# A change to a kernel

A Trainium2 kernel in raw Bass. Each change is traced through the code before it is run; then its result is given, and at the end why.

## The inputs

The reference program's inputs, by name, type and shape:

~~~text
x: float32 [16, 128, 256]
ctx_512: float32 [16, 128, 64]
L0_attn_w_qkv: float32 [768, 256]
L0_attn_wo: float32 [256, 256]
L0_attn_lambda_q1: float32 [16]
L0_attn_lambda_q2: float32 [16]
L0_attn_lambda_k1: float32 [16]
L0_attn_lambda_k2: float32 [16]
L0_attn_gamma: float32 [256]
L0_attn_beta: float32 [256]
L0_ffn_w_router: float32 [8, 256]
L0_ffn_wg: float32 [8, 640, 256]
L0_ffn_wu: float32 [8, 640, 256]
L0_ffn_wd: float32 [8, 256, 640]
L0_ffn_sg: float32 [2, 640, 256]
L0_ffn_su: float32 [2, 640, 256]
L0_ffn_sd: float32 [2, 256, 640]
~~~

## The kernel

This version passes the check below. Parts that the changes do not touch are left out, as marked.

~~~python
from contextlib import ExitStack
import concourse.bass as bass
from concourse import mybir
F32 = mybir.dt.float32
F16 = mybir.dt.float16
ALU = mybir.AluOpType
ACT = mybir.ActivationFunctionType
AX = mybir.AxisListType
P = 128
B, S, E = 16, 128, 256
T = B * S
EC = E // P
HEADS = 16
KV, GRP = 8, 4
SUB, SD = 32, 8
CTX = KV * SD
SLOTS = 32
USED = 3 * SD
NC, NI = SUB // 4, 4
FILLS = 8
WSCALE = 256.0
INIT_LAMBDA = 0.8
LN_EPS = 1e-5
NE, NSH, TOPK, I = 8, 2, 2, 640
NX = NE + NSH
IC = I // P
PW = EC * I
HALVES = ((0, 3), (3, 5))
G = 4
NG, GT = B // G, G * P
STEPS = NSH * IC
# ... lines 32 to 38 stand in the diff
         ("am", 1, 1), ("am", 1, 2), ("am", 1, 3), ("am", 1, 4), ("am", 1, 5), ("am", 1, 6), ("am", 1, 7),
         ("cm", 3, 0), ("cm", 3, 1))),
    (2, (("ae", 2, 0), ("ae", 2, 1), ("ae", 2, 2), ("ae", 2, 3), ("ae", 2, 4), ("ae", 2, 5), ("ae", 2, 6),
         ("ae", 2, 7), ("ce", 4, 0), ("ce", 4, 1), ("ce", 4, 2), ("ce", 4, 3), ("ce", 4, 4), ("ce", 4, 5),
         ("ce", 4, 6), ("ce", 4, 7))),
    (1, (("aqT", 1, 0), ("akT", 1, 0), ("v", 1, 0), ("xT", 0, 0), ("qk", 0, 0), ("are", 1, 0))),
    (1, (("rt", 7, 0), ("cre", 4, 0), ("x2T", 6, 0), ("ckT", 3, 0), ("cqT", 3, 0))),
    (1, (("apv0", 2, 0), ("abk0", 2, 0), ("cpv0", 4, 0), ("cbk0", 4, 0))),
    (1, (("yT", 3, 0), ("cbk1", 5, 0), ("out", 3, 0), ("apv1", 2, 0), ("abk1", 2, 0), ("gm", 2, 0), ("cpv1", 4, 0))),
)
ITERATIONS = B + 7
class Steps:
    def __init__(self, sem, n, b, k=0):
        self.sem, self.n, self.b, self.k = sem, n, b, k
    def mark(self, ins):
        self.k += 1
        assert self.k <= self.n
        ins.then_inc(self.sem, 1)
    def wait(self, eng):
        eng.wait_ge(self.sem, self.b * self.n + self.k)
class Turns:
    def __init__(self, rings, readers):
        self.readers, self.at, self.last = readers, {}, {}
        for size, names in rings:
            order = [(x, n - s, f) for n in range(ITERATIONS) for x, s, f in names if 0 <= n - s < B]
            for i, key in enumerate(order):
                self.at[key] = i
                self.last[key] = order[i - size] if i >= size else None
    def place(self, name, b, f=0):
        return self.at[name, b, f]
    def wait(self, pe, name, b, f=0):
        key = self.last[name, b, f]
        if key:
            sem, per = self.readers[key[0]]
            pe.wait_ge(sem, per * key[1] + (key[2] + 1 if per == FILLS else per))
class Attention:
    pass
def build(nc, a, out):
    ctx = ExitStack()
    sems = ExitStack()
    with sems, ctx:
        def sb(name, shape, dt=F32):
            return ctx.enter_context(nc.sbuf_tensor(name, shape, dt))
        def sem(name):
            return sems.enter_context(nc.semaphore(name))
# ... lines 84 to 86 left out
        wsh = sb("wsh", [P, NSH, 3, 2, PW], F16)
        xin = sb("xin", [P, XR, RW])
        lg = sb("lg", [P, B, NE])
        id16, id32 = sb("id16", [P, P], F16), sb("id32", [P, P])
        mhalf, eps = sb("mhalf", [P, 1]), sb("eps", [P, 1])
        ps = ctx.enter_context(nc.psum_tensor("ps", [P, 8, 512], F32))
# ... lines 93 to 96 left out
        wq_hi, wq_lo = sb("wq_hi", [P, EC, 3 * E], F16), sb("wq_lo", [P, EC, 3 * E], F16)
        wo_hi, wo_lo = sb("wo_hi", [P, EC, E], F16), sb("wo_lo", [P, EC, E], F16)
        wr_hi, wr_lo = sb("wr_hi", [P, EC, NE], F16), sb("wr_lo", [P, EC, NE], F16)
        wr_st = sb("wr_st", [P, EC, NE])
        cos, sin = sb("cos", [P, HEADS]), sb("sin", [P, HEADS])
        mask4 = sb("mask4", [P, P], F16)
# ... lines 103 to 106 left out
        def attention_tiles(p, vheads):
            t = Attention()
            t.qs, t.ks = sb(p + "qs", [P, SUB, SLOTS], F16), sb(p + "ks", [P, SUB, SLOTS], F16)
            t.qm, t.qt, t.kt = (sb(p + n, [P, NC, P], F16) for n in ("qm", "qt", "kt"))
# ... lines 111 to 117 left out
            t.m = ps[:, 6:8, :]
# ... lines 119 to 131 left out
        a_one, c_one, a_out = ps[:, 4, :], ps[:, 5, :], ps[:, 7, :]
        A.xt_hi, A.xt_lo = sb("a_xt_hi", [P, EC, P], F16), sb("a_xt_lo", [P, EC, P], F16)
        A.yt_hi, A.yt_lo = sb("a_yt_hi", [P, EC, P], F16), sb("a_yt_lo", [P, EC, P], F16)
# ... lines 135 to 139 left out
        A.x2t_hi, A.x2t_lo = sb("a_x2t_hi", [P, EC, P], F16), sb("a_x2t_lo", [P, EC, P], F16)
# ... lines 141 to 161 left out
        def load_piece(sp, row, k):
            sp.dma_start(wst[:, k % 2, :], a["wx"][bass.ds(row, 1)].rearrange("o p n -> (o p) n")
                         ).then_inc(s_wst[k % 2], 16)
        def split_high(act, m, k, dst):
            act.wait_ge(s_wst[k % 2], 16 * (m + k // 2) + 16)
            act.activation(dst, wst[:, k % 2, :], ACT.Copy, scale=WSCALE).then_inc(s_xwhi, 1)
        def split_low(dve, m, k, dst, hi, half=None):
            if half != 1:
                dve.wait_ge(s_xwhi, m + 1)
            c = slice(0, PW) if half is None else slice(half * PW // 2, (half + 1) * PW // 2)
            ins = dve.scalar_tensor_tensor(out=dst[:, c], in0=wst[:, k % 2, c], scalar=WSCALE, in1=hi[:, c],
                                           op0=ALU.mult, op1=ALU.subtract)
            if half != 0:
                ins.then_inc(s_xwlo, 1)
# ... lines 176 to 185 left out
        def score_bank(t, kind, b, f):
            name = ("a" if t is A else "c") + kind
            return ps[:, (0 if kind == "m" else 2) + turns.place(name, b, f) % 2, :]
# ... lines 189 to 191 left out
        def _(sp):
            xv = a["x"].rearrange("(b p) c -> p b c", p=P)
            sp.dma_start(x_all[:, 0:1, :], xv[:, 0:1, :]).then_inc(s_x[0], 16)
            sp.dma_start(id32[:], a["id32"]).then_inc(s_id, 16)
            sp.dma_start(wq_st, a["wqkvT"].rearrange("(c p) n -> p c n", p=P)).then_inc(s_wq, 16)
            for dst, src in ((id16, "id16"), (cos, "cos"), (sin, "sin"), (mask4, "mask4"),
                             (grp8, "grp8"), (gam, "gamma"), (bet, "beta")):
                sp.dma_start(dst[:], a[src]).then_inc(s_const, 16)
            sp.dma_start(lam_in[:], a["lams"].rearrange("p (k n) -> p k n", k=4)).then_inc(s_const, 16)
            sp.dma_start(mhalf[:], a["mhalf"]).then_inc(s_const, 16)
            sp.dma_start(x_all[:, 1:4, :], xv[:, 1:4, :]).then_inc(s_x[1], 16)
            sp.dma_start(wo_st, a["woT"].rearrange("(c p) n -> p c n", p=P)).then_inc(s_w, 16)
            sp.dma_start(wr_st[:], a["wrT"].rearrange("(c p) n -> p c n", p=P)).then_inc(s_w, 16)
            sp.dma_start(ctx_all[:], a["ctx"].rearrange("(b p) c -> p b c", p=P)).then_inc(s_ctx, 16)
            sp.dma_start(x_all[:, 4:B, :], xv[:, 4:B, :]).then_inc(s_x[2], 16)
            sp.wait_ge(s_set, 4)
            for k in range(2):
                load_piece(sp, NE * 3 + k, k)
            sp.wait_ge(s_pset, 11)
            sp.dma_start(zero[:, E:E + 1], a["pad_row"]).then_inc(s_rowno, 16)
            sp.dma_start(x_row[:, :, E], a["acc_row"], allow_slow_non_contiguous=True).then_inc(s_rowno, 16)
            for k in range(2, NSH * 3):
                sp.wait_ge(s_xwlo, k - 1)
                load_piece(sp, NE * 3 + k, k)
            sp.wait_ge(s_rowno, 32)
            sp.dma_start(xs.rearrange("(n p) c -> p n c", p=P),
                         zero[:].unsqueeze(1).to_broadcast([P, TILES, RW])).then_inc(s_zero, 16)
            sp.wait_ge(s_zero, 16)
# ... lines 220 to 336 left out
        def _(act):
            act.wait_ge(s_wq, 16)
            act.activation(wq_hi[:], wq_st, ACT.Copy, scale=WSCALE).then_inc(s_whi, 1)
            def setup():
                act.wait_ge(s_w, 32)
                for hi, st in ((wo_hi, wo_st), (wr_hi, wr_st[:])):
                    act.activation(hi[:], st, ACT.Copy, scale=WSCALE).then_inc(s_whi, 1)
# ... lines 344 to 347 left out
            def x_high(b):
                act.wait_ge(A.s_xT, b + 1)
                act.activation(A.xt_hi[:], a_one[:, 0:E].rearrange("p (c n) -> p c n", c=EC),
                               ACT.Copy).then_inc(A.s_xhi, 1)
            def v_in(b):
                act.wait_ge(A.s_vp, b + 1)
                act.activation(A.v[:, :, 0:16], a_one[:, 0:E].rearrange("p (h d) -> p h d", d=16),
                               ACT.Copy, scale=1.0 / WSCALE).then_inc(A.s_vin, 1)
            def q_high(b):
# ... lines 357 to 359 left out
                act.activation(A.qs[:, :, 0:4 * SD].rearrange("p j (r two d) -> p j r two d", r=2, d=SD)[:, :, :, 0, :],
                               A.rq[:, 0:E].rearrange("p (j d) -> p j d", d=SD).unsqueeze(2)
                               .to_broadcast([P, SUB, 2, SD]), ACT.Copy).then_inc(A.s_qhi, 1)
            def k_high(b):
                act.activation(A.ks[:, :, 0:2 * SD].rearrange("p j (r d) -> p j r d", d=SD),
                               A.rq[:, E:2 * E].rearrange("p (j d) -> p j d", d=SD).unsqueeze(2)
                               .to_broadcast([P, SUB, 2, SD]), ACT.Copy).then_inc(A.s_khi, 1)
            def cross_q_high(b):
# ... lines 368 to 370 left out
                act.activation(C.qs[:, :, 0:4 * SD].rearrange("p j (r two d) -> p j r two d", r=2, d=SD)[:, :, :, 0, :],
                               x_all[:, b, :].rearrange("p (j d) -> p j d", d=SD).unsqueeze(2)
                               .to_broadcast([P, SUB, 2, SD]), ACT.Copy).then_inc(C.s_qhi, 1)
            def cross_k_high(b):
# ... lines 375 to 378 left out
                for r in range(2):
                    act.activation(C.ks[:].rearrange("p (g r) s -> p g r s", r=GRP)[:, :, :, r * SD:(r + 1) * SD],
                                   ctx_all[:, b, :].rearrange("p (g d) -> p g d", d=SD).unsqueeze(2)
                                   .to_broadcast([P, KV, GRP, SD]), ACT.Copy).then_inc(C.s_khi, 1)
            def qm_in(t, one, b):
                act.wait_ge(t.s_qT, b + 1)
                act.activation(t.qm[:].rearrange("p c n -> p (c n)"), one.bitcast(F16), ACT.Copy
                               ).then_inc(t.s_qm_in, 1)
            def kt_in(t, one, b):
# ... lines 388 to 390 left out
                act.activation(t.kt[:].rearrange("p c n -> p (c n)"), one.bitcast(F16), ACT.Copy
                               ).then_inc(t.s_kt_in, 1)
            def reqt_in(t, one, b):
                act.wait_ge(t.s_reT, b + 1)
                act.activation(t.qt[:].rearrange("p c n -> p (c n)"), one.bitcast(F16), ACT.Copy
# ... lines 396 to 400 left out
            def ot_in(t, b, k):
                act.wait_ge(t.s_pv, 2 * b + k + 1)
                act.activation(t.ot[:, k, :], t.m[:, k, :], ACT.Copy).then_inc(t.s_ot[k], 1)
            def y_high(b):
                act.wait_ge(A.s_ynT, b + 1)
                act.activation(A.yt_hi[:], a_out[:, 0:E].rearrange("p (c n) -> p c n", c=EC),
                               ACT.Copy).then_inc(A.s_yhi, 1)
            def x2_high(b):
                act.wait_ge(A.s_x2T, b + 1)
                act.activation(A.x2t_hi[:], c_one[:, 0:E].rearrange("p (c n) -> p c n", c=EC),
                               ACT.Copy).then_inc(A.s_x2hi, 1)
# ... lines 412 to 474 left out
        def _(dve):
# ... lines 476 to 515 left out
            def qm_in(t, one, b):
                dve.wait_ge(t.s_qT, b + 1)
                dve.tensor_copy(t.qm[:].rearrange("p c n -> p (c n)"), one.bitcast(F16)).then_inc(t.s_qm_in, 1)
            def kt_in(t, one, b):
# ... lines 520 to 522 left out
                dve.tensor_copy(t.kt[:].rearrange("p c n -> p (c n)"), one.bitcast(F16)).then_inc(t.s_kt_in, 1)
            def reqt_in(t, one, b):
                dve.wait_ge(t.s_reT, b + 1)
                dve.tensor_copy(t.qt[:].rearrange("p c n -> p (c n)"), one.bitcast(F16)).then_inc(t.s_reqt, 1)
# ... lines 527 to 676 left out
        def _(pe):
            pe.wait_ge(s_id, 16)
            def x_T(b):
# ... lines 680 to 682 left out
                for c in range(EC):
                    ins = pe.transpose(a_one[:, c * P:(c + 1) * P], x_all[:, b, c * P:(c + 1) * P], id32[:])
                ins.then_inc(A.s_xT, 1)
            def split_matmul(o, l_hi, l_lo, r_hi, r_lo, chunks):
                n = 0
                for c in range(chunks):
                    for l, r in ((l_hi, r_hi), (l_hi, r_lo), (l_lo, r_hi)):
                        ins = pe.matmul(o, l(c), r(c), start=(n == 0), stop=(n == 3 * chunks - 1))
                        n += 1
                return ins
# ... lines 693 to 704 left out
            def stack_T(src, one, s):
                s16 = src[:].rearrange("p (c i) s -> p c (i s)", i=NI)
                d16 = one.bitcast(F16)
                for c in range(NC):
                    ins = pe.transpose(d16[:, c * P:(c + 1) * P], s16[:, c, :], id16[:])
                ins.then_inc(s, 1)
# ... lines 711 to 724 left out
            def max_scores(t, b, f):
# ... lines 726 to 730 left out
                for j in range(NI):
                    c = NI * (f // 4) + j
                    ins = pe.matmul(score_bank(t, "m", b, f)[:, j * P:(j + 1) * P], t.qm[r, c, :], t.kt[r, c, :],
                                    start=True, stop=True)
                ins.then_inc(t.s_maxfill, 1)
            def exp_scores(t, b, f):
# ... lines 737 to 740 left out
                if t is A:
                    pe.matmul(o.rearrange("p (j n) -> p j n", j=NI), id16[:],
# ... lines 743 to 745 left out
                for j in range(NI):
                    c = NI * (f // 4) + j
                    ins = pe.matmul(o[:, j * P:(j + 1) * P], t.kt[r, c, :], t.qt[r, c, :],
                                    start=t is C, stop=True, skip_group_check=t is A)
                ins.then_inc(t.s_expfill, 1)
            def values_self(b, k):
# ... lines 752 to 755 left out
                for a_ in range(2):
                    for g in range(4):
                        r = 4 * a_ + g
                        i0, j = 2 * (r % 2), r // 2
                        ins = pe.matmul(
# ... lines 761 to 764 left out
                ins.then_inc(A.s_pv, 1)
            def values_cross(b, k):
# ... lines 767 to 770 left out
                for g in range(4):
                    ins = pe.matmul(
                        C.m[32 * g:32 * g + 32, k, :].rearrange("p (i n) -> p i n", i=4),
                        C.v[:, 4 * k + g, :], C.pt[:, 4 * k:4 * k + 4, g, :], start=True, stop=True)
                ins.then_inc(C.s_pv, 1)
            def back_T(t, b, k):
                pe.wait_ge(t.s_ot[k], b + 1)
                turns.wait(pe, ("abk" if t is A else "cbk") + str(k), b)
                for j in range(4):
                    ins = pe.transpose(t.m[:, k, j * P:(j + 1) * P], t.ot[:, k, j * P:(j + 1) * P], id32[:])
                ins.then_inc(t.s_backT, 1)
# ... lines 782 to 785 left out
            def y_T(b):
                pe.wait_ge(A.s_yn, 2 * b + 2)
                turns.wait(pe, "yT", b)
                for c in range(EC):
                    ins = pe.transpose(a_out[:, c * P:(c + 1) * P], A.yn[:, c * P:(c + 1) * P], id32[:])
                ins.then_inc(A.s_ynT, 1)
# ... lines 792 to 798 left out
            def x2_T(b):
                pe.wait_ge(x2_ready, b + 1)
                turns.wait(pe, "x2T", b)
                for c in range(EC):
                    ins = pe.transpose(c_one[:, c * P:(c + 1) * P], x_all[:, b, c * P:(c + 1) * P], id32[:])
                ins.then_inc(A.s_x2T, 1)
# ... lines 805 to 886 left out
                if live(n - 3):
                    stack_k(C, c_one, n - 3)
                if live(n - 4):
                    exp_scores(C, n - 4, 6)
                    exp_scores(C, n - 4, 7)
                if live(n - 1):
                    max_scores(A, n - 1, 7)
                if live(n):
                    project_qk(n)
                if live(n - 3):
                    stack_q(C, c_one, n - 3)
                if live(n - 2):
                    group_mean(n - 2)
                if live(n - 1):
                    restack(A, a_one, n - 1)
                if live(n - 4):
                    values_cross(n - 4, 1)
                if live(n - 3):
                    max_scores(C, n - 3, 0)
                    max_scores(C, n - 3, 1)
                if live(n - 4):
                    back_T(C, n - 4, 0)
            for n in range(ITERATIONS):
                body(n)
        attention.close()
        ctx.close()
        ctx = top
        experts(nc, a, out, ctx, sems, ps, x_all, x_row, wst, wsh, lg, id16, id32, xin, xs, acc,
                s_xwlo, load_piece, split_high, split_low)
def experts(nc, a, out, ctx, sems, ps, x_all, x_row, wst, wsh, lg, id16, id32, xin, xs, acc,
            s_xwlo, load_piece, split_high, split_low):
    def sb(name, shape, dt=F32):
        return ctx.enter_context(nc.sbuf_tensor(name, shape, dt))
    def sem(name):
        return sems.enter_context(nc.semaphore(name))
# ... lines 922 to 939 stand in the diff
    den, wgt = sb("den", [P, B]), [sb("wgt0", [P, B]), sb("wgt1", [P, B])]
    hits = sb("hits", [P, NE, B], F16)
    incl, slot = (early[1][:, k * BE:(k + 1) * BE].rearrange("p (e b) -> p e b", b=B) for k in (1, 2))
    te, off, end = sb("te", [P, NE]), sb("off", [P, NE]), sb("end", [P, NE])
    cmp1 = early[1][:, 3 * BE:3 * BE + NE * T // P].rearrange("p (e t) -> p e t", e=NE)
    cmp2 = early[0][:, 0:NE * NE].rearrange("p (e f) -> p e f", e=NE)
    cmp3 = early[0][:, NE * NE:NE * NE + TILES * NE].rearrange("p (t e) -> p t e", e=NE)
    slf = sb("slf", [P, B])
    sl = [sb("sl0", [P, B], U32), sb("sl1", [P, B], U32)]
    tef, tei = sb("tef", [P, TILES]), sb("tei", [P, TILES], I32)
    bn, mv = sb("e_bn", [P, B, 6]), sb("e_mv", [P, B, 2])
    BL = B // LOADS
    ve, rs, mr, mh = sb("e_ve", [P, BL]), sb("e_rs", [P, B]), sb("e_mr", [P, B]), sb("e_mh", [P, BL])
# ... lines 953 to 959 stand in the diff
    f_const, f_dve, f_nought = sem("f_const"), sem("f_dve"), sem("f_nought")
    f_neg, f_exp, f_hits, f_rank, f_slots, f_tiles = (
        sem("f_neg"), sem("f_exp"), sem("f_hits"), sem("f_rank"), sem("f_slots"), sem("f_tiles"))
    f_scat = [sem(f"f_scat{g}") for g in range(NG)]
    f_wcol, f_wgt, f_init = sem("f_wcol"), sem("f_wgt"), sem("f_init")
    f_gT, f_ghi, f_glo = sem("f_gT"), sem("f_ghi"), sem("f_glo")
    f_xin = [sem(f"f_xin{k}") for k in range(XR)]
    f_xT, f_xhi, f_xlo = sem("f_xT"), sem("f_xhi"), sem("f_xlo")
# ... lines 968 to 974 stand in the diff
    c_mh, c_var, c_ve, c_rs, c_mr, c_nmr, c_n, c_out = (sem("w_" + n_) for n_ in (
        "mh", "var", "ve", "rs", "mr", "nmr", "n", "out"))
    c_ld = [sem(f"w_ld{k}") for k in range(LOADS)]
    N_CONST = 7
    HR = STEPS * NG
    PPG = NE * 3 // NG
    first_piece = lambda g: STEPS - PPG if g == 0 else 0
    def routed_tiles(eng, unit):
        for k in range(TILES):
            unit(k, 0, 0, k)
    with nc.Block() as block:
        @block.sync
        def _(sp):
            for dst, src in ((rev, "rev"), (reset, "reset"), (tile_rows, "tile_rows"), (before, "before"),
                             (tile_no, "tile_no"), (above, "above"), (ones, "ones")):
                sp.dma_start(dst[:], a[src]).then_inc(f_const, 16)
            xsv = xs.rearrange("(n p) c -> n p c", p=P)
            rows = acc[P:P + T, :].rearrange("(b p) c -> p b c", p=P)
            def piece(q, s):
                sp.wait_ge(s_xwlo, NSH * 3 + q - 1)
                load_piece(sp, q, s)
            def first_sum(g):
                sp.wait_ge(f_gy, 2 * g + 2)
                sp.dma_start(rows[:, G * g:G * g + G, :], x_all[:, G * g:G * g + G, :]).then_inc(f_init, 16)
            for g in range(NG):
                for s in range(PPG):
                    piece(PPG * g + s, s)
                if g:
                    first_sum(g - 1)
            def load_tile(n):
                if n < XR:
                    if n == 0:
                        for g in range(NG):
                            sp.wait_ge(f_scat[g], 16 * TOPK * G)
                else:
                    sp.wait_ge(f_acc, 16 * (n - XR + 1))
                sp.dma_start(xin[:, n % XR, :], xsv[n]).then_inc(f_xin[n % XR], 16)
# ... lines 1012 to 1019 stand in the diff
            for k in range(LOADS):
                sp.wait_ge(c_n, BL * (k + 1))
                sp.dma_start(out[k * BL * P:(k + 1) * BL * P, :].rearrange("(b p) c -> p b c", p=P),
                             x_all[:, BL * k:BL * k + BL, :]).then_inc(c_out, 16)
            sp.wait_ge(c_out, 16 * LOADS)
        @block.gpsimd
        def _(pool):
            pool.memset(nought[:], 0.0).then_inc(f_nought, 1)
            pool.memset(mh[:], -0.5).then_inc(c_mh, 1)
            pool.wait_ge(f_wgt, TOPK)
            pool.wait_ge(f_slots, TOPK)
            def scatter(g, k, nth):
                bs = slice(G * g, G * g + G)
                if k:
                    pool.wait_ge(f_scat[g], 16 * G)
                pool.tensor_copy(x_row[:, bs, E + 1], wgt[k][:, bs]).then_inc(f_wcol, 1)
                pool.wait_ge(f_wcol, nth + 1)
                for b in range(G * g, G * g + G):
                    pool.indirect_dma_start(xs, bass.IndirectOffsetOnAxis(ap=sl[k][:, b:b + 1], axis=0),
                                            x_row[:, b, :], None).then_inc(f_scat[g], 16)
            for nth, (g, k) in enumerate(((0, 0), (1, 0), (0, 1), (2, 0), (1, 1), (3, 0), (2, 1), (3, 1))):
                scatter(g, k, nth)
            def add_tile(n):
                pool.wait_ge(f_y, n + 1)
                if n:
                    pool.wait_ge(f_acc, 16 * n)
                else:
                    pool.wait_ge(f_init, 16 * NG)
                row = xin[:, n % XR, E:E + 1].bitcast(U32)
                pool.indirect_dma_start(acc, bass.IndirectOffsetOnAxis(ap=row, axis=0), y_sb[:, n % 2, :], None,
                                        compute_op=ALU.add).then_inc(f_acc, 16)
            for n in range(TILES):
                add_tile(n)
            def power(k):
                pool.wait_ge(c_var, BL * (k + 1))
# ... lines 1055 to 1067 left out
        def _(act):
            act.wait_ge(f_neg, 1)
            act.activation(sg[:], sg[:], ACT.Exp, scale=-1.0).then_inc(f_exp, 1)
            def group_high(g):
                act.wait_ge(f_gT, g + 1)
                for c in range(EC):
                    act.activation(xg_hi[:, c, :], xgp[:, c, :], ACT.Copy).then_inc(f_ghi, 1)
            def tanh(h, k, n):
                act.wait_ge(f_up, h + 1)
                if not isinstance(h, int) or h >= 2:
                    act.wait_ge(f_hlo, h - 1)
                act.activation(th[:, k % 2, 0:n], gate[:, k % 2, 0:n], ACT.Tanh, scale=0.5 / WSCALE
                               ).then_inc(f_th, 1)
            def hidden_high(h, k, dst):
                act.wait_ge(f_hid, h + 1)
                act.activation(dst, th[:, k % 2, 0:dst.shape[-1]], ACT.Copy).then_inc(f_hhi, 1)
            def group(g):
                for s in range(STEPS):
                    h = STEPS * g + s
                    tanh(h, s, GT)
                    k = s - first_piece(g)
                    if 0 <= k < PPG:
                        split_high(act, NSH * 3 // 2 + PPG // 2 * g, k, wr[:, PPG * g + k, 0, :])
                    if s == STEPS - 1 and g < NG - 1:
                        group_high(g + 1)
                    hidden_high(h, s, ht_hi[:, s % 2, 0:GT])
            def norm(k):
                act.wait_ge(c_nmr, k + 1)
                for b in range(k * BL, (k + 1) * BL):
                    act.activation(x_all[:, b, :], x_all[:, b, :], ACT.Identity, bias=mr[:, b:b + 1],
                                   scale=rs[:, b:b + 1]).then_inc(c_n, 1)
            def y_out(n):
                act.wait_ge(f_down, n + 1)
                if n >= 2:
                    act.wait_ge(f_acc, 16 * (n - 1))
                act.activation(y_sb[:, n % 2, :], yr, ACT.Copy, scale=xin[:, n % XR, E + 1:E + 2]).then_inc(f_y, 1)
            def x_high(n, k):
                act.wait_ge(f_xT, n + 1)
                act.activation(xr_hi[:, k % 2, :, :].rearrange("p c n -> p (c n)"), xrp,
                               ACT.Copy).then_inc(f_xhi, 1)
            group_high(0)
            for g in range(NG):
                group(g)
            def unit(n, i, m, k):
                for half in range(2):
                    c0, c1 = HALVES[half]
# ... lines 1114 to 1127 stand in the diff
        @block.vector
        def _(dve):
            steps = Steps(f_dve, 200, 0)
            st = lambda ins: (steps.mark(ins), steps.wait(dve))
            def over_b(v, n):
                return v.unsqueeze(2).to_broadcast([P, B, n])
            def over_e(v, n):
                return v.unsqueeze(1).to_broadcast([P, n, v.shape[1]])
            def scores():
                dve.wait_ge(f_exp, 1)
                dve.wait_ge(f_const, 16 * N_CONST)
                st(dve.tensor_scalar(sg[:], sg[:], 1.0, None, ALU.add))
                st(dve.reciprocal(sg[:], sg[:]))
            def choose(k):
                st(dve.tensor_reduce(top[k][:], sg[:], AX.X, ALU.max))
                st(dve.tensor_tensor(key[:], sg[:], over_b(top[k][:], NE), ALU.is_ge))
                st(dve.tensor_tensor(key[:], key[:], over_e(rev[:], B), ALU.mult))
                st(dve.tensor_reduce(kmax[:], key[:], AX.X, ALU.max))
                st(dve.tensor_tensor(oh[k][:], key[:], over_b(kmax[:], NE), ALU.is_equal))
                if k == 0:
                    st(dve.scalar_tensor_tensor(out=sg[:], in0=oh[k][:], scalar=-2.0, in1=sg[:],
                                                op0=ALU.mult, op1=ALU.add))
                else:
                    dve.tensor_tensor(hits[:].rearrange("p e b -> p b e"), oh[0][:], oh[1][:],
                                      ALU.add).then_inc(f_hits, 1)
            def weights_of_choices():
                st(dve.tensor_tensor(den[:], top[0][:], top[1][:], ALU.add))
                st(dve.reciprocal(den[:], den[:]))
                for k in range(TOPK):
                    dve.scalar_tensor_tensor(out=wgt[k][:], in0=top[k][:], scalar=1.0 / WSCALE, in1=den[:],
                                             op0=ALU.mult, op1=ALU.mult).then_inc(f_wgt, 1)
            def ranks():
                dve.wait_ge(f_rank, 1)
                flat = lambda v: v.rearrange("p e b -> p (e b)")
                st(dve.tensor_tensor_scan(flat(incl), reset[:], total, 0.0, ALU.mult, ALU.add))
                st(dve.tensor_tensor(flat(slot), flat(incl), total, ALU.subtract))
# ... lines 1164 to 1179 left out
            def tile_experts():
                st(dve.tensor_tensor(cmp3[:], tile_no[:].unsqueeze(2).to_broadcast([P, TILES, NE]),
                                     over_e(end[:], TILES), ALU.is_ge))
# ... lines 1183 to 1185 left out
            def group_low(g):
                for c in range(EC):
                    dve.wait_ge(f_ghi, EC * g + c + 1)
                    dve.tensor_tensor(xg_lo[:, c, :], xgp[:, c, :], xg_hi[:, c, :], ALU.subtract
# ... lines 1190 to 1198 left out
            def hidden_low(h, k, dst, hi):
                dve.wait_ge(f_hhi, h + 1)
                dve.tensor_tensor(dst, th[:, k % 2, 0:dst.shape[-1]], hi, ALU.subtract).then_inc(f_hlo, 1)
# ... lines 1202 to 1205 left out
            def add_group(g):
                dve.wait_ge(f_gdown, g + 1)
                dve.wait_ge(f_scat[g], 16 * TOPK * G)
                for t in range(2):
                    xa = x_all[:, G * g + 2 * t:G * g + 2 * t + 2, :]
                    dve.scalar_tensor_tensor(out=xa, in0=ps[:, 4 + t, :].rearrange("p (b c) -> p b c", c=E),
                                             scalar=1.0 / WSCALE, in1=xa, op0=ALU.mult, op1=ALU.add
                                             ).then_inc(f_gy, 1)
            def piece_low(g, s, half):
                k = s - first_piece(g)
                if 0 <= k < PPG:
                    w = wr[:, PPG * g + k, :, :]
                    split_low(dve, NSH * 3 + PPG * g + k, k, w[:, 1, :], w[:, 0, :], half)
            def group(g, extra=None):
                for s in range(STEPS):
                    h = STEPS * g + s
                    swiglu(h, s, GT)
                    if s == STEPS - 1 and g < NG - 1:
                        group_low(g + 1)
                    piece_low(g, s, 0)
                    hidden_low(h, s, ht_lo[:, s % 2, 0:GT], ht_hi[:, s % 2, 0:GT])
                    if s == 0 and g:
                        add_group(g - 1)
                    piece_low(g, s, 1)
                    if extra:
                        extra(s)
            def routing(s):
                if s == 0:
                    scores()
                    choose(0)
                elif s == 1:
                    choose(1)
                elif s == 2:
                    weights_of_choices()
                elif s == 4:
                    ranks()
                elif s == 5:
                    offsets()
                elif s == 6:
                    slots()
                elif s == 7:
                    tile_experts()
            dve.tensor_scalar(sg[:], lg[:], -87.0, None, ALU.max).then_inc(f_neg, 1)
            group_low(0)
            group(0, extra=routing)
            for g in range(1, NG):
                group(g)
            def x_low(n, k):
                dve.wait_ge(f_xhi, n + 1)
# ... lines 1255 to 1268 stand in the diff
                    h = HR + 2 * n + half
# ... lines 1270 to 1279 stand in the diff
        def _(pe):
            def group_T(g):
                for t in range(G):
                    for c in range(EC):
                        ins = pe.transpose(xgp[:, c, t * P:(t + 1) * P], x_all[:, G * g + t, c * P:(c + 1) * P],
                                           id32[:])
                ins.then_inc(f_gT, 1)
            def split_products(o, ls, rs_, first=True, last=True):
                n, m = 0, 3 * len(ls)
                for l, r in zip(ls, rs_):
                    for x, y in ((0, 0), (0, 1), (1, 0)):
                        ins = pe.matmul(o, l[x], r[y], start=(first and n == 0), stop=(last and n == m - 1),
                                        skip_group_check=not (first and last))
                        n += 1
                return ins
            def group_up(g, h, s):
                e, j = s // IC, s % IC
                if not isinstance(h, int) or h >= 2:
                    pe.wait_ge(f_hid, h - 1)
                for dst, m in ((gate, 0), (up, 1)):
                    for c in range(EC):
                        if s == 0 and m == 0:
                            pe.wait_ge(f_glo, EC * g + c + 1)
                        at = slice(c * I + j * P, c * I + (j + 1) * P)
                        ins = split_products(dst[:, s % 2, :], [(wsh[:, e, m, 0, at], wsh[:, e, m, 1, at])],
                                             [(xg_hi[:, c, :], xg_lo[:, c, :])], c == 0, c == EC - 1)
                ins.then_inc(f_up, 1)
            def group_down(h, s):
                e, j, p = s // IC, s % IC, s % 2
                if s == 0:
                    for k in range(G // 2):
                        pe.matmul(ps[:, 4 + k, :].rearrange("p (j n) -> p j n", n=P), nought[:],
                                  nought[:].unsqueeze(1).to_broadcast([P, 512 // P, P]),
                                  start=True, stop=False, skip_group_check=True)
                pe.wait_ge(f_hlo, h + 1)
                for t in range(G):
                    r = slice(t * P, (t + 1) * P)
                    ins = split_products(yp[:, t, :], [(ht_hi[:, p, r], ht_lo[:, p, r])],
                                         [(wsh[:, e, 2, 0, j * E:(j + 1) * E], wsh[:, e, 2, 1, j * E:(j + 1) * E])],
                                         first=False, last=(s == STEPS - 1))
                if s == STEPS - 1:
                    ins.then_inc(f_gdown, 1)
            def group(g, rank_at=None):
                for s in range(STEPS):
                    h = STEPS * g + s
                    group_up(g, h, s)
                    if s == rank_at:
                        pe.wait_ge(f_const, 16 * N_CONST)
                        pe.wait_ge(f_hits, 1)
                        hf = hits[:].rearrange("p e b -> p (e b)")
                        pe.matmul(rank, above[:], hf, start=True, stop=True)
                        pe.matmul(total, ones[:], hf, start=True, stop=True).then_inc(f_rank, 1)
                    if s == 1 and g:
                        pe.wait_ge(f_gy, 2 * g)
                    if s:
                        group_down(h - 1, s - 1)
                    elif g:
                        group_down(h - 1, STEPS - 1)
                    if s == STEPS - 3 and g < NG - 1:
                        group_T(g + 1)
            def x_T(n):
                pe.wait_ge(f_xin[n % XR], 16 * (n // XR + 1))
                for c in range(EC):
                    ins = pe.transpose(xrp[:, c * P:(c + 1) * P], xin[:, n % XR, c * P:(c + 1) * P], id32[:])
                ins.then_inc(f_xT, 1)
            def tile_up(n, k, half, w):
                pe.wait_ge(f_hid, HR + 2 * n + half - 1)
                c0, c1 = HALVES[half]
                for dst, m in ((gate, 0), (up, 1)):
                    ins = split_products(
                        dst[:, half, 0:(c1 - c0) * P],
                        [(xr_hi[:, k % 2, c, :], xr_lo[:, k % 2, c, :]) for c in range(EC)],
# ... lines 1352 to 1371 stand in the diff
                return lambda m, r, lo, w_: wr[:, bass.ds(e + m, 1), r, lo:lo + w_].rearrange("p o n -> p (o n)")
            group_T(0)
            pe.wait_ge(f_nought, 1)
            for g in range(NG):
                group(g, rank_at=None if g else 3)
            pe.wait_ge(s_xwlo, 3 * NX)
# ... lines 1378 to 1403 stand in the diff
    inv = (1.0 / np.float32(10000.0) ** (np.arange(0, hd, 2, dtype=np.float32) / np.float32(hd))).astype(np.float32)
    ang = np.arange(S, dtype=np.float32)[:, None] * inv[None, :]
    ang = np.concatenate([ang, ang], axis=-1)
    sign = np.where(np.arange(hd) < hd // 2, -1.0, 1.0).astype(np.float32)
    n = np.arange(P)
    return {
        "cos": (np.cos(ang) / np.float32(WSCALE)).astype(np.float32),
        "sin": (np.sin(ang) * sign / np.float32(WSCALE)).astype(np.float32),
        "mask4": np.where(n[:, None] > n[None, :], 4.0, 0.0).astype(np.float16),
        "id16": np.eye(P, dtype=np.float16),
        "id32": np.eye(P, dtype=np.float32),
        "grp8": np.where(n[:, None] // 8 == n[None, :] // 8, 0.125, 0.0).astype(np.float32),
        "mhalf": np.full((P, 1), -0.5, np.float32),
        **{k: np.ascontiguousarray(np.broadcast_to(v, (P,) + v.shape)) for k, v in {
            "rev": np.arange(NE, 0, -1).astype(np.float32),
            "reset": np.tile(np.where(np.arange(B) == 0, 0.0, 1.0), NE).astype(np.float32),
            "tile_rows": (np.arange(T // P) * P).astype(np.float32),
            "before": (np.arange(NE)[None, :] < np.arange(NE)[:, None]).astype(np.float32),
            "tile_no": np.arange(TILES).astype(np.float32),
        }.items()},
        "above": (n[:, None] < n[None, :]).astype(np.float16),
        "ones": np.ones((P, P), np.float16),
        "pad_row": n.astype(np.uint32).reshape(P, 1).view(np.float32),
        "acc_row": (P + np.arange(T, dtype=np.uint32).reshape(B, P).T).copy().view(np.float32),
    }
def kernel(**inputs):
    import numpy as np
    import concourse.bacc as bacc
    from concourse.bass_utils import run_bass_kernel_spmd
    g = lambda n: np.asarray(inputs[n])
    arrays = {
        "x": g("x").reshape(T, E),
        "ctx": g("ctx_512").reshape(T, CTX),
        "wqkvT": np.ascontiguousarray(g("L0_attn_w_qkv").T),
        "woT": np.ascontiguousarray(g("L0_attn_wo").T),
        "wrT": np.ascontiguousarray(g("L0_ffn_w_router").T),
# ... lines 1440 to 1455 left out
~~~

## The check

Each version is built for the chip and then run in the instruction-level simulator with its race detector on. The run must end, and the outputs must be finite and agree with the reference within bounds. A version can fail by a data race, a semaphore race, a deadlock, NaN or inf, wrong values, a read of memory that it has not written, or a refusal by the build. The simulator fills memory that was never written with NaN and refuses most reads of bytes that still belong to an earlier tile.

## Change 1, to the kernel above

~~~diff
--- before.py
+++ after.py
@@ -32,7 +32,7 @@
 TILES = T * TOPK // P + NE - 1
 ROWS = TILES * P
 RW = E + 2
-XR = 4
+XR = 6
 LOADS = 8
 RINGS = (
     (2, (("cm", 4, 2), ("cm", 4, 3), ("cm", 4, 4), ("cm", 4, 5), ("cm", 4, 6), ("cm", 4, 7), ("am", 1, 0),
@@ -922,18 +922,21 @@
     U32, I32 = mybir.dt.uint32, mybir.dt.int32
     BE = B * NE
     wr = sb("wr", [P, NE * 3, 2, PW], F16)
-    xg_hi, xg_lo = sb("xg_hi", [P, EC, GT], F16), sb("xg_lo", [P, EC, GT], F16)
-    xr_hi, xr_lo = sb("xr_hi", [P, 2, EC, P], F16), sb("xr_lo", [P, 2, EC, P], F16)
+    xt_h = sb("xt_h", [P, 4 * I], F16)
+    xg_hi, xg_lo = (xt_h[:, k * EC * GT:(k + 1) * EC * GT].rearrange("p (c n) -> p c n", c=EC) for k in range(2))
+    ht = xt_h[:].rearrange("p (k r j n) -> p k r j n", k=2, r=2, j=IC)
+    xr = sb("xr", [P, 2, 2, EC, P], F16)
+    xr_hi, xr_lo = xr[:, 0], xr[:, 1]
     th = sb("th", [P, 2, GT])
-    ht_hi, ht_lo = sb("ht_hi", [P, 2, GT], F16), sb("ht_lo", [P, 2, GT], F16)
-    hs = sb("hs", [P, 2, I], F16)
-    ht = sb("ht", [P, IC, 2, P], F16)
+    hid = sb("hid", [P, 4 * I], F16)
+    ht_hi, ht_lo = (hid[:, k * 2 * GT:(k + 1) * 2 * GT].rearrange("p (s n) -> p s n", s=2) for k in range(2))
+    hs = hid[:].rearrange("p (k r c) -> p k r c", k=2, r=2)
     y_sb = sb("y_sb", [P, 2, E])
     rev, reset, tile_rows = sb("rev", [P, NE]), sb("reset", [P, BE]), sb("tile_rows", [P, T // P])
     before, tile_no = sb("before", [P, NE, NE]), sb("tile_no", [P, TILES])
     nought = sb("nought", [P, P], F16)
     above, ones = sb("above", [P, P], F16), sb("ones", [P, P], F16)
-    early = [y_sb[:].rearrange("p k c -> p (k c)"), hs[:].bitcast(F32).rearrange("p k c -> p (k c)")]
+    early = [y_sb[:].rearrange("p k c -> p (k c)"), xr[:].rearrange("p r k c n -> p (r k c n)").bitcast(F32)]
     sg, key = sb("sg", [P, B, NE]), early[1][:, 0:BE].rearrange("p (b e) -> p b e", e=NE)
     oh = [sb("oh0", [P, B, NE]), sb("oh1", [P, B, NE])]
     top, kmax = [sb("top0", [P, B]), sb("top1", [P, B])], sb("kmax", [P, B])
@@ -953,7 +956,6 @@
     gate, up = ps[:, 0:2, :], ps[:, 2:4, :]
     yp = ps[:, 4:6, :].rearrange("p k (t c) -> p (k t) c", c=E)
     yr = ps[:, 4, 0:E]
-    htp = [ps[:, 5 + 2 * k, :].bitcast(F16)[:, 0:(c1 - c0) * 2 * P] for k, (c0, c1) in enumerate(HALVES)]
     xgp = ps[:, 6:8, :]
     xrp = ps[:, 6, 0:E]
     rank, total = ps[:, 7, 0:BE], ps[:, 7, 256:256 + BE]
@@ -968,7 +970,7 @@
     f_up = sem("f_up")
     f_th, f_act, f_hid = sem("f_th"), sem("f_act"), sem("f_hid")
     f_hhi, f_hlo = sem("f_hhi"), sem("f_hlo")
-    f_hT, f_hTin = sem("f_hT"), [sem("f_hTin0"), sem("f_hTin1")]
+    f_hT = [sem("f_hT0"), sem("f_hT1")]
     f_gdown, f_gy = sem("f_gdown"), sem("f_gy")
     f_down, f_y = sem("f_down"), sem("f_y")
     f_acc = sem("f_acc")
@@ -1012,8 +1014,14 @@
             for n in range(XR):
                 load_tile(n)
             first_sum(NG - 1)
-            for n in range(XR, TILES):
-                load_tile(n)
+            for n in range(TILES):
+                sp.wait_ge(f_hlo, HR + 2 * n + 2)
+                if n >= 2:
+                    sp.wait_ge(f_down, n - 1)
+                sp.dma_start_transpose(out=ht[:, n % 2].rearrange("p r j n -> p (r j) n"),
+                                       in_=hs[:, n % 2].rearrange("p r c -> p (r c)")).then_inc(f_hT[n % 2], 16)
+                if n + XR - 2 >= XR and n + XR - 2 < TILES:
+                    load_tile(n + XR - 2)
             sp.wait_ge(f_acc, 16 * TILES)
             for k in range(LOADS):
                 sp.dma_start(x_all[:, BL * k:BL * k + BL, :], rows[:, BL * k:BL * k + BL, :]).then_inc(c_ld[k], 16)
@@ -1114,14 +1122,14 @@
                     tanh(HR + 2 * n + half, half, (c1 - c0) * P)
                     if half == 0 and k < TILES - 1:
                         x_high(n + 1, k + 1)
-                    hidden_high(HR + 2 * n + half, half, hs[:, 0, c0 * P:c1 * P])
-                if n:
-                    y_out(n - 1)
-                act.wait_ge(f_hT, 2 * n + 1)
-                act.activation(ht[:, 0:HALVES[0][1], :, :].rearrange("p j r n -> p (j r n)"), htp[0],
-                               ACT.Copy).then_inc(f_hTin[0], 1)
+                    if half == 0 and n >= 2:
+                        act.wait_ge(f_hT[n % 2], 16 * (n // 2))
+                    hidden_high(HR + 2 * n + half, half, hs[:, n % 2, 0, c0 * P:c1 * P])
+                if n >= 2:
+                    y_out(n - 2)
             x_high(0, 0)
             routed_tiles(act, unit)
+            y_out(TILES - 2)
             y_out(TILES - 1)
             for k in range(LOADS):
                 norm(k)
@@ -1255,14 +1263,8 @@
                 dve.tensor_tensor(xr_lo[:, k % 2, :, :].rearrange("p c n -> p (c n)"), xrp,
                                   xr_hi[:, k % 2, :, :].rearrange("p c n -> p (c n)"), ALU.subtract
                                   ).then_inc(f_xlo, 1)
-            def second_half_in(n):
-                dve.wait_ge(f_hT, 2 * n + 2)
-                dve.tensor_copy(ht[:, HALVES[1][0]:, :, :].rearrange("p j r n -> p (j r n)"), htp[1]
-                                ).then_inc(f_hTin[1], 1)
             def unit(n, i, m, k):
-                if m or k:
-                    second_half_in(n - 1)
-                else:
+                if n == 0:
                     add_group(NG - 1)
                 for half in range(2):
                     c0, c1 = HALVES[half]
@@ -1270,10 +1272,9 @@
                     swiglu(h, half, (c1 - c0) * P)
                     if half == 0 and k < TILES - 1:
                         x_low(n + 1, k + 1)
-                    hidden_low(h, half, hs[:, 1, c0 * P:c1 * P], hs[:, 0, c0 * P:c1 * P])
+                    hidden_low(h, half, hs[:, n % 2, 1, c0 * P:c1 * P], hs[:, n % 2, 0, c0 * P:c1 * P])
             x_low(0, 0)
             routed_tiles(dve, unit)
-            second_half_in(TILES - 1)
             for b in range(B):
                 spread(b)
         @block.tensor
@@ -1352,20 +1353,11 @@
                         [(w(m, 0, c * I + c0 * P, (c1 - c0) * P), w(m, 1, c * I + c0 * P, (c1 - c0) * P))
                          for c in range(EC)])
                 ins.then_inc(f_up, 1)
-            def h_T(n, half):
-                pe.wait_ge(f_hlo, HR + 2 * n + half + 1)
-                c0, c1 = HALVES[half]
-                for j in range(c0, c1):
-                    for r in range(2):
-                        o = (2 * (j - c0) + r) * P
-                        ins = pe.transpose(htp[half][:, o:o + P], hs[:, r, j * P:(j + 1) * P], id16[:])
-                ins.then_inc(f_hT, 1)
             def down(n, w):
-                for half in range(2):
-                    pe.wait_ge(f_hTin[half], n + 1)
-                if not isinstance(n, int) or n:
+                pe.wait_ge(f_hT[n % 2], 16 * (n // 2 + 1))
+                if n:
                     pe.wait_ge(f_y, n)
-                split_products(yr, [(ht[:, j, 0, :], ht[:, j, 1, :]) for j in range(IC)],
+                split_products(yr, [(ht[:, n % 2, 0, j, :], ht[:, n % 2, 1, j, :]) for j in range(IC)],
                                [(w(2, 0, j * E, E), w(2, 1, j * E, E)) for j in range(IC)]).then_inc(f_down, 1)
             def weights_of(n):
                 e = pe.value_load(tei[0:1, bass.ds(n, 1)], min_val=0, max_val=3 * (NE - 1))
@@ -1378,26 +1370,23 @@
             pe.wait_ge(f_tiles, 1)
             pe.wait_ge(f_glo, EC * NG)
             x_T(0)
-            w = weights_of(0)
+            w = [weights_of(0)]
             for n in range(TILES):
                 if n == 0:
                     group_down(HR - 1, STEPS - 1)
                 pe.wait_ge(f_xlo, n + 1)
-                tile_up(n, n, 0, w)
-                if n:
-                    h_T(n - 1, 1)
+                tile_up(n, n, 0, w[n])
                 if n < TILES - 1:
                     x_T(n + 1)
-                tile_up(n, n, 1, w)
-                w_next = weights_of(n + 1) if n < TILES - 1 else None
-                if n:
-                    down(n - 1, w_last)
-                else:
+                tile_up(n, n, 1, w[n])
+                if n == 1:
                     pe.wait_ge(f_gy, 2 * NG)
-                h_T(n, 0)
-                w_last, w = w, w_next
-            h_T(TILES - 1, 1)
-            down(TILES - 1, w_last)
+                if n >= 2:
+                    down(n - 2, w[n - 2])
+                if n < TILES - 1:
+                    w.append(weights_of(n + 1))
+            down(TILES - 2, w[TILES - 2])
+            down(TILES - 1, w[TILES - 1])
 def constants():
     import numpy as np
     hd = E // HEADS
~~~

### Trace

1. Hunks, in order.
   - `XR` goes 4 to 6, so `xin` has six slots of 1032 bytes.
   - `xt_h` (2560 F16) holds `xg_hi`/`xg_lo` and `ht`.
   - `xr` joins `xr_hi`/`xr_lo`.
   - `hid` (2560 F16) holds `ht_hi`/`ht_lo` and a two-slot `hs`.
   - `early[1]` moves from `hs` to `xr`.
   - `htp` (banks 5 and 7) goes.
   - `f_hT` becomes two semaphores; `f_hTin` goes.
   - SP gains a DMA transpose per tile and interleaves `load_tile`.
   - ACT: `hidden_high` targets `hs[n % 2]` with a wait on `f_hT`; `y_out` lags by two; the copy into `ht` goes.
   - DVE: `second_half_in` goes.
   - PE: `h_T` goes; `down` lags by two and reads `ht[n % 2]`; `w` becomes a list.

2. Sizes of the shared buffers. `xg_hi` and `xg_lo` take EC*GT = 1024 each, 2048 of 2560. `ht` is 2*2*5*128 = 2560. `ht_hi`/`ht_lo` take 1024 each in `hid`; `hs` is 2*2*640 = 2560. `xr` is 1024 F16 = 512 F32. `early[1]` needs 3*128 + 8*16 = 512, so `cmp1` ends exactly at the end. All fit.

3. Space. `xg`, `ht`, `ht_hi`/`ht_lo` and `hs` took 4096 + 2560 + 4096 + 2560 = 13312 bytes; now they take 10240. `xin` adds 2064, so the expert phase falls by 1008 bytes. `xin` is also live during attention, where the growth is 2064 bytes. That phase's allocations are partly left out, so its total cannot be formed.

4. Does routing still use `early[1]` when `xr` is first written? The printed users are `key`, `incl`, `slot` and `cmp1`, in routing steps 0 to 7 of group 0. `x_high(0)` waits `f_xT >= 1`, and PE issues `x_T(0)` only after `pe.wait_ge(f_tiles, 1)` and `pe.wait_ge(f_glo, EC * NG)`. The latter is reached by `group_low(3)`, much later on DVE than routing. Closed.

5. Can the first transpose overwrite live `xg`? Tile 0 writes `xt_h` 0..1280 after `sp.wait_ge(f_hlo, HR + 2 * n + 2)`, which is 42 with HR = 40. Reaching 42 needs tile 0's tanh, hence `f_up` 42 from `tile_up(0, 0, 1, w[0])`. PE has issued every `group_up` by then, and the Trainium skill's TensorE page says matmuls complete in program order. Tile 1 fills 1280..2560 later still. Closed.

6. Can `hs` overwrite live `ht_hi`/`ht_lo`? `hs[0]` is `hid` 0..1280: all of `ht_hi` and part of `ht_lo` slot 0. Step h = 39 uses slot 1, `hid` 512..1024 and 1536..2048. Its reader, `group_down(HR - 1, STEPS - 1)`, is issued before `tile_up(0, 0, 0, w[0])`. The first `hidden_high` of tile 0 waits `f_hid` 41, which DVE gives after `f_up` 41. So those reads are complete. DVE's own read for h = 39 is covered because that `group_down` waited `f_hlo >= 40`. Closed.

7. Reuse of `hs`. n = 2: ACT waits `f_hT[0] >= 16`, the transpose of tile 0. n = 3: `f_hT[1] >= 16`, tile 1. n = 20: `f_hT[0] >= 160`, ten even transposes, 0 to 18. n = 38: 304, nineteen. DVE's low half waits `f_hhi`, incremented after that ACT wait, and so is ordered too. The second half on ACT follows the same wait. Closed.

8. Reuse of `ht` and the count on `f_hT`. Before transpose n, SP waits `f_down >= n - 1`, so `down(n - 2)` has finished with the slot. `down(n - 2)` itself waited for its full `f_hT` count, so two transposes of one parity never share the semaphore in flight. `down(0)` waits 16, `down(20)` waits 16*11 = 176, `down(38)` waits 320 on the even semaphore: 20 even tiles. Odd tiles end at 304 for tile 37. This heeds the skill's DMA warning about two in-flight DMAs on one semaphore.

9. Is the transpose legal and does its layout match? Source: SBUF [128, 1280] F16. Destination: SBUF [128, 10, 128]. It is issued from SP, with a 2-byte dtype and 128 partitions. Source column r*640 + j*128 + c lands in block 5r + j, partition c, token n; that is `ht[:, n % 2, r, j, :]` as `down` reads it. The element offset 1280 is 2560 bytes, a multiple of 32. The base addresses of `hid` and `xt_h` depend on an allocator that is not printed, and `xin` is now 6192 bytes, not a multiple of 32; whether the allocator rounds is open. The Trainium skill does not say how the builder accepts the three-dimensional output.

10. Could transposes corrupt one another? All printed ones come from SP, hence one stream. The Pool DMAs are ordinary indirect copies and accumulates, and the DMA page says a transpose beside ordinary DMAs needs nothing.

11. `xin` slots. Tiles 0 to 5 load first. SP trip n = 2 loads tile 6 after `f_acc >= 16`, the add of tile 0. Trip 20 loads tile 24 after `f_acc >= 304`, the add of tile 18. Trip 34 loads tile 38; trips 35 to 38 load nothing. TILES is 32 + 7 = 39, so all are covered. The add of tile n - 6 follows its `y_out` and `x_T`, and `add_tile` serialises itself by `f_acc`. Closed.

12. Does SP's interleaving deadlock? On trip n it waits for `add_tile(n - 2)`, which needs `y_out(n - 2)` in ACT unit n after `hidden_high`, and `down(n - 2)` in PE trip n. PE there needs transpose n - 2, already issued. PE's `x_T(n + 1)` needs a load issued on SP trip n - 3, which needs the add of tile n - 5; its `y_out` lies in ACT unit n - 3. ACT unit n needs transpose n - 2, which needs `down(n - 4)` from PE trip n - 2. Every wait points backward.

13. Start. `add_group(3)` on DVE needs `f_gdown` 4, given by PE in trip 0 before `tile_up`. PE waits `f_gy >= 8` in trip 1, before `down(0)` in trip 2. SP's `first_sum(3)` needs the same eight and supplies the last `f_init` for `add_tile(0)`. Closed.

14. End. PE trip 38 runs `down(36)`; ACT unit 38 runs `y_out(36)`. `down(37)` waits `f_y >= 37`, then `y_out(37)`; `down(38)` waits `f_y >= 38`, then `y_out(38)`. SP's last transpose waits `f_down >= 37`, which trip 38 gives.

15. PSUM and `y_sb`. `down(n)` waits `f_y >= n`, so bank 4 is not written while ACT reads it. Bank 6 is rewritten by `x_T(n + 1)` only after `f_xlo >= n + 1`, which also follows the ACT read. `xr` slot (n + 1) % 2 is written after `x_T(n + 1)`, later on PE than `tile_up(n - 1)`. `y_out(n)` waits `f_acc >= 16 * (n - 1)`, the add of n - 2. Closed.

16. Weights. After `down(n - 2)` PE loads `w[n + 1]`, so live values are those of n - 1, n and n + 1: three, as with `w_last`, `w` and `w_next`. `down(n - 2, w[n - 2])` pairs tile and expert correctly.

17. Weighing. No race, miscount or cycle remains in the printed lines. The riskiest access is the transpose into `ht` and out of `hs`; it closes by `sp.wait_ge(f_hlo, HR + 2 * n + 2)`, `sp.wait_ge(f_down, n - 1)` and ACT's wait on `f_hT`. What stays open is refusal by the build: attention-phase space, base alignment or the output shape of the transpose. The forecast is a pass.

Verdict before the run: it passes the check (chance of passing: 77 in 100).

### Result

The version passed the check.

## Why change 1 passed

A near version failed with a semaphore race:

~~~text
SemaphoreRace: SP (I-8865) increments semaphore 232:f_hT from 16 to 32 and is not ordered after PE (I-20979)'s wait for it >= 16, which can be met by SP (I-8863) (incremented it to 16) and also by this update: on hardware the wait may pass after either.
~~~

From that version to this one:

~~~diff
--- before.py
+++ after.py
@@ -971,5 +971,5 @@
     f_th, f_act, f_hid = sem("f_th"), sem("f_act"), sem("f_hid")
     f_hhi, f_hlo = sem("f_hhi"), sem("f_hlo")
-    f_hT = sem("f_hT")
+    f_hT = [sem("f_hT0"), sem("f_hT1")]
     f_gdown, f_gy = sem("f_gdown"), sem("f_gy")
     f_down, f_y = sem("f_down"), sem("f_y")
@@ -1020,5 +1020,5 @@
                     sp.wait_ge(f_down, n - 1)
                 sp.dma_start_transpose(out=ht[:, n % 2].rearrange("p r j n -> p (r j) n"),
-                                       in_=hs[:, n % 2].rearrange("p r c -> p (r c)")).then_inc(f_hT, 16)
+                                       in_=hs[:, n % 2].rearrange("p r c -> p (r c)")).then_inc(f_hT[n % 2], 16)
                 if n + XR - 2 >= XR and n + XR - 2 < TILES:
                     load_tile(n + XR - 2)
@@ -1124,5 +1124,5 @@
                         x_high(n + 1, k + 1)
                     if half == 0 and n >= 2:
-                        act.wait_ge(f_hT, 16 * (n - 1))
+                        act.wait_ge(f_hT[n % 2], 16 * (n // 2))
                     hidden_high(HR + 2 * n + half, half, hs[:, n % 2, 0, c0 * P:c1 * P])
                 if n >= 2:
@@ -1355,5 +1355,5 @@
                 ins.then_inc(f_up, 1)
             def down(n, w):
-                pe.wait_ge(f_hT, 16 * (n + 1))
+                pe.wait_ge(f_hT[n % 2], 16 * (n // 2 + 1))
                 if n:
                     pe.wait_ge(f_y, n)
~~~

The easiest place to break is the completion count of the new DMA transposes. SP may issue transpose 1 while transpose 0 is still in flight: it waits only for `f_hlo`, and `sp.wait_ge(f_down, n - 1)` starts at n = 2.

The near version put both on one `f_hT`. Its message says SP I-8865 raises `f_hT` from 16 to 32 and is not ordered after PE I-20979's wait for >= 16, which I-8863 also can meet. Likely these are transposes 1 and 0 and the wait in `down(0)`. The DMA page gives the chip's side: two DMAs in flight on one semaphore can fill a count before the first has fully landed.

Here `.then_inc(f_hT[n % 2], 16)` puts neighbours on different semaphores. The next increment of the same one is transpose n + 2, held by `f_down >= n + 1`. That needs `down(n)`, which has already passed `pe.wait_ge(f_hT[n % 2], 16 * (n // 2 + 1))`.

ACT's wait in unit n, `16 * (n // 2)`, is met by transpose n - 2. Transpose n waits `f_hlo >= HR + 2 * n + 2`, which needs the `hidden_high` that ACT issues after that wait.

The rule behind the message: an increment that could also meet a wait must be ordered after it, or after the increments that the wait counts.

The trace in hindsight. The forecast was right. Step 8 decided it: `down(n - 2)` waits its full count before SP may issue transpose n, so transposes of one parity never overlap on a semaphore. Step 7 recounts correctly (160 and 304) but treats ACT's waits as protection of `hs`; it does not ask what orders the next increment after them.

The pass settles, for the build and simulator, the doubts of steps 3, 9 and 17: attention-phase space, base alignment and the three-dimensional transpose output. Steps 3 and 9 rested on left-out allocations, and step 9 also on unseen builder behaviour, which they said. Behaviour on a chip is not run.

To carry over. When per-tile copies become DMAs that can be in flight two at a time, check for every wait that the next increment of the same semaphore is ordered after it, or after the increments that it counts. With two slots, one semaphore per slot and a reuse wait on the consumer gave that order here.
